# Edge-message stage of layer 2: node and edge features joined in one buffer with a single first-layer matmul, a split-bf16 message bias, and reordered steps in the edge and node phases

A Trainium2 kernel in raw Bass, reviewed for correctness before it was run.

## The reference

~~~python
import numpy as np
import jax
import jax.numpy as jnp
def _softmax(x, axis=-1):
    return jax.nn.softmax(x, axis=axis)
def _gelu(x):
    return jax.nn.gelu(x, approximate=True)
def _silu(x):
    return jax.nn.silu(x)
def _sigmoid(x):
    return jax.nn.sigmoid(x)
def _layernorm(x, axis=-1, eps=1e-05):
    m = jnp.mean(x, axis=axis, keepdims=True)
    v = jnp.var(x, axis=axis, keepdims=True)
    return (x - m) / jnp.sqrt(v + eps)
def _scatter_add(tgt, idx, src, axis=0):
    return tgt.at[idx].add(src)
def _segment_sum(src, seg, n):
    return jax.ops.segment_sum(src, seg, n)
kernel_name = 'mk_gnn_preln_d2_gnn_r64_4edf25'
def setup_inputs(seed: int=0):
    np.random.seed(seed)
    _w = jnp.asarray
    def _rec_inputs():
        import jax
        import jax.numpy as jnp
        _gk = jax.random.key(seed)
        x = -0.000202 + 1 * jax.random.normal(jax.random.fold_in(_gk, 1), (100000, 64), jnp.float32)
        src = jax.random.randint(jax.random.fold_in(_gk, 2), (25000,), 0, 100000, jnp.int32)
        dst = jnp.minimum((100000 * jax.random.uniform(jax.random.fold_in(_gk, 3), (25000,)) ** 2.0).astype(jnp.int32), 99999)
        _o = jnp.argsort(dst, stable=True)
        src = src[_o]
        dst = dst[_o]
        edge_attr_32 = -5.3897e-05 + 0.999841 * jax.random.normal(jax.random.fold_in(_gk, 12), (25000, 32), jnp.float32)
        return (x, src, dst, edge_attr_32)
    x, src, dst, edge_attr_32 = _rec_inputs()
    def _L0_gnn_setup():
        import jax, jax.numpy as jnp
        import numpy as np
        N_NODES = 100000
        N_EDGES = 25000
        IN_FEAT = 64
        OUT_FEAT = 64
        key = jax.random.key(seed)
        k1, k2, k3, k4, k5 = jax.random.split(key, 5)
        h = jax.random.normal(k1, (N_NODES, IN_FEAT), dtype=jnp.float32)
        src = jax.random.randint(k2, (N_EDGES,), 0, N_NODES, dtype=jnp.int32)
        dst = jax.random.randint(k3, (N_EDGES,), 0, N_NODES, dtype=jnp.int32)
        W = jax.random.normal(k4, (OUT_FEAT, 2 * IN_FEAT), dtype=jnp.float32) * (1.0 / np.sqrt(2 * IN_FEAT))
        b = jax.random.normal(k5, (OUT_FEAT,), dtype=jnp.float32) * 0.01
        return {'h': h, 'src': src, 'dst': dst, 'W': W, 'b': b}
    _L0_gnn_all = _L0_gnn_setup()
    _L0_gnn_in = {k: v for k, v in _L0_gnn_all.items() if k in ('W', 'b')}
    del _L0_gnn_all
    def _L1_gnn_setup():
        import jax, jax.numpy as jnp
        import numpy as np
        N_NODES, N_EDGES = (50000, 12500)
        NODE_DIM, EDGE_DIM, HIDDEN, NUM_LAYERS = (64, 32, 64, 2)
        IN_MSG = NODE_DIM + EDGE_DIM
        IN_UPD = NODE_DIM + HIDDEN
        key = jax.random.key(seed)
        ks = jax.random.split(key, 12)
        def w(k, shape, fan_in):
            return jax.random.normal(k, shape, jnp.float32) * (1.0 / np.sqrt(fan_in))
        return {'node_features': jax.random.normal(ks[0], (N_NODES, NODE_DIM), jnp.float32), 'edge_features': jax.random.normal(ks[1], (N_EDGES, EDGE_DIM), jnp.float32), 'msg_w1': w(ks[2], (NUM_LAYERS, IN_MSG, HIDDEN), IN_MSG), 'msg_b1': w(ks[3], (NUM_LAYERS, HIDDEN), IN_MSG), 'msg_w2': w(ks[4], (NUM_LAYERS, HIDDEN, HIDDEN), HIDDEN), 'msg_b2': w(ks[5], (NUM_LAYERS, HIDDEN), HIDDEN), 'upd_w1': w(ks[6], (IN_UPD, HIDDEN), IN_UPD), 'upd_b1': w(ks[7], (HIDDEN,), IN_UPD), 'upd_w2': w(ks[8], (HIDDEN, NODE_DIM), HIDDEN), 'upd_b2': w(ks[9], (NODE_DIM,), HIDDEN), 'src': jax.random.randint(ks[10], (N_EDGES,), 0, N_NODES, dtype=jnp.int32), 'dst': jax.random.randint(ks[11], (N_EDGES,), 0, N_NODES, dtype=jnp.int32)}
    _L1_gnn_all = _L1_gnn_setup()
    _L1_gnn_in = {k: v for k, v in _L1_gnn_all.items() if k in ('msg_w1', 'msg_b1', 'msg_w2', 'msg_b2', 'upd_w1', 'upd_b1', 'upd_w2', 'upd_b2')}
    del _L1_gnn_all
    return {'x': x, 'src': src, 'dst': dst, 'edge_attr_32': edge_attr_32, 'L0_gnn_W': _L0_gnn_in['W'], 'L0_gnn_b': _L0_gnn_in['b'], 'L1_gnn_msg_w1': _L1_gnn_in['msg_w1'], 'L1_gnn_msg_b1': _L1_gnn_in['msg_b1'], 'L1_gnn_msg_w2': _L1_gnn_in['msg_w2'], 'L1_gnn_msg_b2': _L1_gnn_in['msg_b2'], 'L1_gnn_upd_w1': _L1_gnn_in['upd_w1'], 'L1_gnn_upd_b1': _L1_gnn_in['upd_b1'], 'L1_gnn_upd_w2': _L1_gnn_in['upd_w2'], 'L1_gnn_upd_b2': _L1_gnn_in['upd_b2']}
def reference(x, src, dst, edge_attr_32, L0_gnn_W, L0_gnn_b, L1_gnn_msg_w1, L1_gnn_msg_b1, L1_gnn_msg_w2, L1_gnn_msg_b2, L1_gnn_upd_w1, L1_gnn_upd_b1, L1_gnn_upd_w2, L1_gnn_upd_b2):
    import jax
    import jax.numpy as jnp
    def _L0_gnn_ref(h, src, dst, W, b):
        import jax, jax.numpy as jnp
        import numpy as np
        N_NODES = 100000
        N_EDGES = 25000
        IN_FEAT = 64
        OUT_FEAT = 64
        N = h.shape[0]
        msgs = h[src]
        sums = jax.ops.segment_sum(msgs, dst, num_segments=N)
        deg = jax.ops.segment_sum(jnp.ones((src.shape[0],), h.dtype), dst, num_segments=N)
        h_N = sums / jnp.maximum(deg, 1.0)[:, None]
        h_total = jnp.concatenate([h, h_N], axis=1)
        return h_total @ W.T + b
    def _L1_gnn_ref(node_features, edge_features, msg_w1, msg_b1, msg_w2, msg_b2, upd_w1, upd_b1, upd_w2, upd_b2, src, dst):
        import jax, jax.numpy as jnp
        import numpy as np
        N_NODES, N_EDGES = (50000, 12500)
        NODE_DIM, EDGE_DIM, HIDDEN, NUM_LAYERS = (64, 32, 64, 2)
        IN_MSG = NODE_DIM + EDGE_DIM
        IN_UPD = NODE_DIM + HIDDEN
        n_nodes = node_features.shape[0]
        combined = jnp.concatenate([node_features[src], edge_features], axis=-1)
        msg = jnp.zeros((combined.shape[0], msg_w2.shape[-1]), combined.dtype)
        for l in range(msg_w1.shape[0]):
            h = jax.nn.relu(combined @ msg_w1[l] + msg_b1[l])
            msg = msg + (h @ msg_w2[l] + msg_b2[l])
        agg = jax.ops.segment_sum(msg, dst, num_segments=n_nodes)
        deg = jax.ops.segment_sum(jnp.ones((dst.shape[0],), msg.dtype), dst, num_segments=n_nodes)
        agg = agg / (deg[:, None] + 1e-08)
        comb2 = jnp.concatenate([node_features, agg], axis=-1)
        return jax.nn.relu(comb2 @ upd_w1 + upd_b1) @ upd_w2 + upd_b2
    h = jnp.maximum(_layernorm(x, axis=-1), 0.0)
    x = x + _L0_gnn_ref(h, src, dst, L0_gnn_W, L0_gnn_b)
    h = jnp.maximum(_layernorm(x, axis=-1), 0.0)
    x = x + _L1_gnn_ref(h, edge_attr_32, L1_gnn_msg_w1, L1_gnn_msg_b1, L1_gnn_msg_w2, L1_gnn_msg_b2, L1_gnn_upd_w1, L1_gnn_upd_b1, L1_gnn_upd_w2, L1_gnn_upd_b2, src, dst)
    return x
_drawn_inputs = setup_inputs
def setup_inputs(seed=0):
    import zlib
    import numpy as np
    out = dict(_drawn_inputs(seed))
    spreads = {}
    factors = {'L0_gnn_b': 6.54}
    for name, (base, spread) in spreads.items():
        noise = np.random.default_rng([zlib.crc32(name.encode()), seed]).standard_normal(out[name].shape)
        drawn = base * np.exp(spread * noise) if base else spread * noise
        out[name] = jnp.asarray(drawn.astype(out[name].dtype))
    for name, factor in factors.items():
        out[name] = (out[name] * factor).astype(out[name].dtype)
    return out
~~~

## The kernel before

This version passed the check below.

Parts that the change does not touch are left out, as marked.

~~~python
import concourse.bass as bass
from concourse import mybir
from collections import namedtuple
from contextlib import ExitStack
FP32 = mybir.dt.float32
I32 = mybir.dt.int32
BF16 = mybir.dt.bfloat16
ALU = mybir.AluOpType
ACT = mybir.ActivationFunctionType
AX = mybir.AxisListType
def gnn_program(nc, x, src, dst, edge_attr, gnn_w, gnn_b, msg_w1, msg_b1, msg_w2, msg_b2,
                upd_w1, upd_b1, upd_w2, upd_b2, out):
    N, D = x.shape
    E = src.shape[0]
    DE = edge_attr.shape[1]
    P = 128
    G = 16
    CHUNK = P * G
    NFULL = N // CHUNK
    STEPS = NFULL + 1
    PREST = (N - NFULL * CHUNK) // G
    assert PREST * G + NFULL * CHUNK == N
    Q = 4
    T = STEPS * Q
    assert (T - Q) * P < E <= T * P
    EPAD = T * P
    TF = E // P
    EREST = E - TF * P
    H = T // 2
    UNROLL = 4
    assert STEPS % UNROLL == 1
    GD = G * D
    QD = Q * D
    NBLK = GD // P
    R1 = D + 1
    EPS = 1e-5
    SENT = 1 << 17
    x1_d = nc.dram_tensor("x1_scratch", (N + EPAD, D), FP32, kind="Internal").ap()
    agg_d = nc.dram_tensor("agg_scratch", (N + EPAD, D), FP32, kind="Internal").ap()
    ctx = ExitStack()
    with ctx:
        def sb(name, shape, dt=FP32):
            return ctx.enter_context(nc.sbuf_tensor(name, shape, dt))
        def pb(name, cols):
            return ctx.enter_context(nc.psum_tensor(name, [P, cols], FP32))
        def sem(name):
            return ctx.enter_context(nc.semaphore(name))
# ... lines 48 to 58 left out
        dst_f = sb("dst_f", [P, T])
        next_f = sb("next_f", [P, T])
        spare_f = sb("spare_f", [P, T])
        spare_i = sb("spare_i", [P, T], I32)
        dst_pair = sb("dst_pair", [P, T, 2])
        w_raw = sb("w_raw", [P, 2, P])
        w_bd = sb("w_bd", [P, 2, P])
        u1_bd = sb("u1_bd", [P, P])
        u2_bd = sb("u2_bd", [P, P])
        w1h = sb("w1h", [P, 2, P])
        w1e = sb("w1e", [P, Q, P])
        w2 = sb("w2", [P, D])
        w2t = sb("w2t", [D, P])
        u1b = sb("u1b", [D, D])
        w2u = sb("w2u", [P, D])
        b2c = sb("b2c", [D, 2])
        b2sum = sb("b2sum", [D, P])
        b2u = sb("b2u", [1, Q, D])
        b1c = sb("b1c", [P, 1])
        ub1c = sb("ub1c", [P, 1])
        brow = sb("brow", [1, 2, D])
        left = sb("left", [1, 2, D])
        parts = sb("parts", [1, 2, 3, NBLK, D], BF16)
        bias3 = sb("bias3", [3, 2, NBLK * D], BF16)
        first_i = sb("first_i", [1, STEPS + 1], I32)
        first_f = sb("first_f", [1, STEPS])
        chunk_i = sb("chunk_i", [1, STEPS], I32)
# ... lines 86 to 101 left out
        stats = sb("stats", [P, 3, G + Q])
        stat = stats[:, :, 0:G]
        state = stats[:, :, G:G + Q]
        eps = sb("eps", [P, 1])
        cols = [sb(f"cols{k}", [P, Q, 2]) for k in range(2)]
        same = [sb(f"same{k}", [P, Q, 2, P]) for k in range(2)]
        msg = [sb(f"msg{k}", [P, Q, R1]) for k in range(2)]
        run = [sb(f"run{k}", [P, Q, R1]) for k in range(2)]
        rdeg = sb("rdeg", [P, 2 * Q])
        ea = [sb(f"ea{k}", [P, Q * DE]) for k in range(UNROLL)]
        eaT = [sb(f"eaT{k}", [P, P]) for k in range(2)]
        res = [sb(f"res{k}", [P, GD]) for k in range(2)]
        hid = [sb(f"hid{k}", [P, Q * P]) for k in range(2)]
        psD = pb("psD", 512)
        psT = [pb(f"psT{k}", 512) for k in range(2)]
        psY = pb("psY", 1024)
        psE = pb("psE", 512)
        psR = pb("psR", 512)
        psH = pb("psH", 512)
        def wait(eng, s, value):
# ... lines 122 to 144 left out
        pool_const = sem("pool_const")
        rows_conv = sem("rows_conv")
        idxT = sem("idxT")
        prep = sem("prep")
        w_prep = sem("w_prep")
        w_pe = sem("w_pe")
        bias_loaded = sem("bias_loaded")
        bias_split = sem("bias_split")
        bias_moved = sem("bias_moved")
        need0_ready = sem("need0_ready")
        need1_ready = sem("need1_ready")
        x1_landed = sem("x1_landed")
        agg_landed = sem("agg_landed")
        run_filled = sem("run_filled")
        idx_ready = sem("idx_ready")
        agg_zeroed = sem("agg_zeroed")
        a_x = sems("a_x", UNROLL)
        a_gath = sems("a_gath", UNROLL)
        a_stored = sems("a_stored", UNROLL)
# ... lines 164 to 169 left out
        b_scat = sems("b_scat", UNROLL)
        b_stored = sems("b_stored", UNROLL)
        def stage(prefix, names):
            return namedtuple(prefix, names)(*(sem(f"{prefix}_{n}") for n in names))
        LN = ["sum", "xc", "sq", "ss", "std", "rstd", "h"]
        SEG = ["cols", "dstb", "same", "msg", "run_pe", "run", "deg", "rdeg", "rows"]
        ad = stage("ad", LN + ["tr0", "tr1", "hT0", "hT1", "y0", "y1", "x1_0", "x1"])
        ae = stage("ae", LN + SEG + ["tr", "hT", "w"])
        bd = stage("bd", LN + ["tr0", "tr1", "hT0", "hT1", "p0", "p1", "r0", "r1", "y0", "y1", "out0", "out"])
        be = stage("be", LN + SEG + ["tr", "hT", "eatr", "eaT", "hid_pe", "hid", "w"])
        fills = [(zeros, 0.0), (u1_bd, 0.0), (u2_bd, 0.0), (w1h, 0.0), (w1e, 0.0), (ones, 1.0), (eps, EPS), (ones3, 1.0)]
        FILLED_W = 4
        FILLED_ALL = FILLED_W + len(fills)
        RUN_FILLED = 3
        WA_DMAS = 4
        WB_DMAS = 2 * (2 + 2 + 2) + 2 * Q + 3
        block = ctx.enter_context(nc.Block())
        def node_chunk(t, i):
            return t[bass.ds(i * CHUNK, CHUNK), :].rearrange("(p g) d -> p (g d)", p=P)
        def node_rest(t):
            return t[NFULL * CHUNK:N, :].rearrange("(p g) d -> p (g d)", p=PREST)
        @block.sync
        def _(sp):
            def load_rows(k, v, first):
                n = E - first
# ... lines 195 to 202 left out
                sp.dma_start(rows_i[k][full - H:full - H + 1, P:P + rest],
                             v[first + full * P:first + n].rearrange("(q c) -> q c", q=1)
                             ).then_inc(rows_loaded[k], 16)
            def load_layer2():
                sp.wait_ge(filled, FILLED_ALL)
                for a in range(2):
                    lo = a * D
                    sp.dma_start(u1_bd[lo:lo + D, lo:lo + D], upd_w1[0:D, :]).then_inc(wb_loaded, 16)
                    sp.dma_start(u2_bd[lo:lo + D, lo:lo + D], upd_w2[:, :]).then_inc(wb_loaded, 16)
                    for layer in range(2):
                        sp.dma_start(w1h[lo:lo + D, a, layer * D:(layer + 1) * D], msg_w1[layer, 0:D, :]
                                     ).then_inc(wb_loaded, 16)
                    sp.dma_start(ub1c[lo:lo + D, :], upd_b1.rearrange("(f o) -> f o", o=1)).then_inc(wb_loaded, 16)
                    sp.dma_start(b2c[:, a:a + 1], msg_b2[a, :].rearrange("(f o) -> f o", o=1)
                                 ).then_inc(wb_loaded, 16)
                for q in range(Q):
                    for layer in range(2):
                        sp.dma_start(w1e[q * DE:(q + 1) * DE, q, layer * D:(layer + 1) * D],
                                     msg_w1[layer, D:D + DE, :]).then_inc(wb_loaded, 16)
                sp.dma_start(w2[:, :], msg_w2.rearrange("l f o -> (l f) o")).then_inc(wb_loaded, 16)
                sp.dma_start(u1b[:, :], upd_w1[D:2 * D, :]).then_inc(wb_loaded, 16)
                sp.dma_start(b1c[:, :], msg_b1.rearrange("l (f o) -> (l f) o", o=1)).then_inc(wb_loaded, 16)
            def load_x(t, i, k, u, landed):
                if isinstance(i, int) and i == STEPS - 1:
                    sp.dma_start(xin[u][0:PREST, :], node_rest(t)).then_inc(landed[u], 16)
                else:
                    sp.dma_start(xin[u][:, :], node_chunk(t, i)).then_inc(landed[u], 16)
            def store_x(of, t, i, u, stored):
                if isinstance(i, int) and i == STEPS - 1:
                    sp.dma_start(node_rest(t), of[0:PREST, :]).then_inc(stored[u], 16)
                else:
                    sp.dma_start(node_chunk(t, i), of[:, :]).then_inc(stored[u], 16)
            load_rows(0, src, 0)
            load_x(x, 0, 0, 0, a_x)
# ... lines 237 to 253 left out
            def step_a(i, k, u):
                if real(i):
                    if real(i + 3):
                        wait(sp, ad.y1, i)
                        load_x(x, i + 3, k + (u + 3) // UNROLL, (u + 3) % UNROLL, a_x)
                    if isinstance(i, int) and i == 0:
                        sp.wait_ge(filled, FILLED_ALL)
                    if isinstance(i, int) and i == STEPS - 1:
                        sp.dma_start(node_rest(agg_d), zeros[0:PREST, :]).then_inc(agg_zeroed, 16)
                    else:
                        sp.dma_start(node_chunk(agg_d, i), zeros[:, :]).then_inc(agg_zeroed, 16)
                    sp.dma_start(x1_d[bass.ds(N + i * (Q * P), Q * P), :].rearrange("(p q) d -> p (q d)", p=P),
                                 zeros[:, 0:QD]).then_inc(a_spare[u], 16)
                if real(i - 2):
                    sp.wait_ge(a_spare[(u + 2) % UNROLL], 16 * (k + (u - 2) // UNROLL + 1))
                    sp.wait_ge(a_stored[(u + 2) % UNROLL], 16 * (k + (u - 2) // UNROLL + 1))
                    sp.sem_inc(x1_landed, 1)
                if real(i - 1):
                    sp.wait_ge(ad.x1, i)
                    store_x(res[(u + 1) % 2], x1_d, i - 1, (u - 1) % UNROLL, a_stored)
                if isinstance(i, int) and i == 2:
                    load_layer2()
            steps(sp, step_a, lag=2)
            for u in range(UNROLL):
                sp.wait_ge(a_scat[u], 16 * Q * ((STEPS - 1 - u) // UNROLL + 1))
            def step_ea(i, k, u):
                wait(sp, be.eatr, i - UNROLL + 1)
                if isinstance(i, int) and i == STEPS - 1:
                    e0 = i * Q * P
                    nf = TF - i * Q
                    sp.dma_start(ea[u][:, 0:nf * DE].rearrange("p (q c) -> p q c", c=DE),
                                 edge_attr[e0:e0 + nf * P, :].rearrange("(q p) c -> p q c", p=P)
                                 ).then_inc(b_ea[u], 16)
                    sp.dma_start(ea[u][0:EREST, nf * DE:(nf + 1) * DE], edge_attr[e0 + nf * P:E, :]
                                 ).then_inc(b_ea[u], 16)
                else:
                    sp.dma_start(ea[u][:, :].rearrange("p (q c) -> p q c", c=DE),
                                 edge_attr[bass.ds(i * (Q * P), Q * P), :].rearrange("(q p) c -> p q c", p=P)
                                 ).then_inc(b_ea[u], 16)
            steps(sp, step_ea)
            sp.wait_ge(need1_ready, 5)
            def load_agg(i, s):
                sp.wait_ge(agg_landed, sp.value_load(need[0:1, 1, bass.ds(i, 1)], min_val=1, max_val=STEPS))
                if isinstance(i, int) and i == STEPS - 1:
                    sp.dma_start(agg[s][0:PREST, :], node_rest(agg_d)).then_inc(b_agg[s], 16)
                else:
# ... lines 300 to 302 left out
            def step_b(i, k, u):
                if real(i + 1):
                    wait(sp, bd.p1, i)
                    load_agg(i + 1, (u + 1) % 2)
                if real(i - 1):
                    sp.wait_ge(bd.out, i)
                if real(i + 3):
                    load_x(x1_d, i + 3, k + (u + 3) // UNROLL, (u + 3) % UNROLL, b_x)
# ... lines 311 to 315 left out
        def norm_sum(dve, s, i, xv, st):
            wait(dve, s.xc, i)
            nc.vector.tensor_reduce(st[:, 0, :], xv, AX.X, ALU.add).then_inc(s.sum, 1)
        def norm_center(dve, s, i, xv, st, centered):
            n = xv.shape[1]
            wait(dve, s.h, i - 1)
            dve.wait_ge(s.sum, i + 1)
            nc.vector.scalar_tensor_tensor(out=centered[:, :].rearrange("p (g d) -> p g d", d=D),
                                           in0=st[:, 0, :].unsqueeze(2).to_broadcast([P, n, D]), scalar=-1.0 / D,
                                           in1=xv, op0=ALU.mult, op1=ALU.add).then_inc(s.xc, 1)
        def norm_square(act, s, i, centered, squared):
            act.wait_ge(s.xc, i + 1)
            wait(act, s.ss, i)
            nc.scalar.activation(squared[:, :], centered[:, :], ACT.Square, scale=D ** -0.5).then_inc(s.sq, 1)
        def norm_var(dve, s, i, squared, st):
            dve.wait_ge(s.sq, i + 1)
            nc.vector.tensor_reduce(st[:, 1, :], squared[:, :].rearrange("p (g d) -> p g d", d=D), AX.X,
                                    ALU.add).then_inc(s.ss, 1)
        def norm_std(act, s, i, st):
            act.wait_ge(s.ss, i + 1)
            nc.scalar.activation(st[:, 1, :], st[:, 1, :], ACT.Sqrt, bias=eps[:, 0:1]).then_inc(s.std, 1)
        def norm_rstd(dve, s, i, st):
            dve.wait_ge(s.std, i + 1)
            nc.vector.reciprocal(st[:, 2, :], st[:, 1, :]).then_inc(s.rstd, 1)
        def norm_relu(dve, s, i, centered, st, to, done=None):
            n = st.shape[2]
            dve.wait_ge(s.rstd, i + 1)
            nc.vector.scalar_tensor_tensor(out=to[:, :].rearrange("p (g d) -> p g d", d=D),
                                           in0=centered[:, :].rearrange("p (g d) -> p g d", d=D), scalar=0.0,
                                           in1=st[:, 2, :].unsqueeze(2).to_broadcast([P, n, D]),
                                           op0=ALU.max, op1=ALU.mult).then_inc(done or s.h, 1)
        def transposes(to, of, n, done):
            for j in range(n):
                last = nc.tensor.transpose(to[:, j * P:(j + 1) * P], of[:, j * P:(j + 1) * P], ident[:, :])
            last.then_inc(done, 1)
        def dst_columns(i, b):
            return nc.vector.tensor_copy(cols[b][:, :, :], dst_pair[:, bass.ds(i * Q, Q), :])
        def dst_rows(pe, s, i, b):
            pe.wait_ge(s.cols, i + 1)
            wait(pe, s.same, i)
            for q in range(Q):
                last = nc.tensor.transpose(psD[:, q * P:(q + 1) * P], cols[b][:, q, 0:1].to_broadcast([P, P]),
                                           ident[:, :])
            last.then_inc(s.dstb, 1)
        def dst_compare(dve, s, i, b):
            dve.wait_ge(s.dstb, i + 1)
            wait(dve, s.run_pe, Q * (i - 1))
            nc.vector.tensor_tensor(
                same[b][:, :, :, :],
                psD[:, :].rearrange("p (q o e) -> p q o e", q=Q, o=1).to_broadcast([P, Q, 2, P]),
                cols[b][:, :, :].unsqueeze(3).to_broadcast([P, Q, 2, P]), ALU.is_equal).then_inc(s.same, 1)
        def dst_sums(pe, s, i, b, tiles=range(Q)):
            pe.wait_ge(s.same, i + 1)
            pe.wait_ge(s.msg, i + 1)
            for q in tiles:
# ... lines 371 to 373 left out
                nc.tensor.matmul(to, same[b][:, q, 0, :], msg[b][:, q, :], start=True, stop=False)
                nc.tensor.matmul(to, same[b][:, q, 1, :], before, start=False, stop=True).then_inc(s.run_pe, 1)
        def dst_sums_out(act, s, i, b, tiles):
            wait(act, s.rows, i - 1)
            for q in tiles:
                act.wait_ge(s.run_pe, i * Q + q + 1)
                nc.scalar.copy(run[b][:, q, :], psR[:, q * R1:(q + 1) * R1]).then_inc(s.run, 1)
        def dst_rows_out(dve, s, i, b, op, by):
            dve.wait_ge(s.run, (i + 1) * Q)
# ... lines 383 to 386 left out
            nc.vector.tensor_tensor(edge_rows[:, bass.ds(i * QD, QD)].rearrange("p (q d) -> p q d", d=D),
                                    run[b][:, :, 0:D], rdeg[:, Q:2 * Q].unsqueeze(2).to_broadcast([P, Q, D]),
                                    ALU.mult).then_inc(s.rows, 1)
        @block.gpsimd
        def _(pool):
            nc.gpsimd.memset(ident[:, :], 1.0).then_inc(pool_const, 1)
            nc.gpsimd.memset(sel[:, :], 1.0).then_inc(pool_const, 1)
            nc.gpsimd.iota(spare_i[:, :], [[P, T]], base=N, channel_multiplier=1).then_inc(pool_const, 1)
# ... lines 395 to 442 left out
        def _(dve):
# ... lines 444 to 471 left out
            dve.wait_ge(idxT, 2)
            nc.vector.tensor_copy(dst_f[:, :], psE[:, 0:T]).then_inc(prep, 1)
            nc.vector.tensor_copy(dst_pair[:, :, 0], psE[:, 0:T]).then_inc(prep, 1)
            dve.wait_ge(idxT, 3)
            nc.vector.tensor_copy(next_f[:, :], psR[:, 0:T]).then_inc(prep, 1)
# ... lines 477 to 481 left out
            nc.vector.tensor_tensor(next_f[:, :], next_f[:, :], dst_f[:, :], ALU.not_equal).then_inc(prep, 1)
            nc.vector.tensor_tensor(dst_f[:, :], dst_f[:, :], spare_f[:, :], ALU.subtract).then_inc(prep, 1)
            dve.wait_ge(prep, 9)
            nc.vector.tensor_tensor(dst_f[:, :], dst_f[:, :], next_f[:, :], ALU.mult).then_inc(prep, 1)
# ... lines 486 to 488 left out
            nc.vector.tensor_copy(w_bd[:, :, :], psT[0][:, 0:2 * P].rearrange("p (a c) -> p a c", a=2)
                                  ).then_inc(w_prep, 1)
            def needs_of_x1():
                nc.vector.tensor_copy(first_i[:, 0:STEPS], dst_pair[0:1, 0:T:Q, 0]).then_inc(need0_ready, 1)
# ... lines 493 to 509 left out
                nc.vector.tensor_scalar(need[:, 1, :], need_f[:, :], 1.0, None, ALU.max).then_inc(need1_ready, 1)
            def weights_layer2():
                dve.wait_ge(wb_loaded, 16 * WB_DMAS)
                nc.vector.tensor_tensor(b2sum[:, :], b2c[:, 0:1].to_broadcast([D, P]),
                                        b2c[:, 1:2].to_broadcast([D, P]), ALU.add).then_inc(w_prep, 1)
                dve.wait_ge(w_pe, 2)
                nc.vector.tensor_copy(w2t[:, :], psT[1][0:D, 0:P]).then_inc(w_prep, 1)
                dve.wait_ge(w_pe, 3)
                nc.vector.tensor_copy(w2u[:, :], psY[:, 0:D]).then_inc(w_prep, 1)
                nc.vector.tensor_copy(b2u[:, :, :], psY[0:1, D:2 * D].unsqueeze(1).to_broadcast([1, Q, D])
                                      ).then_inc(w_prep, 1)
            def edge_view(i):
                return edge_rows[:, bass.ds(i * QD, QD)].rearrange("p (q d) -> p q d", d=D)
            def node_view(u):
                return xin[u][:, :].rearrange("p (g d) -> p g d", d=D)
            def sums_a(i, k, u):
                if real(i):
                    dve.wait_ge(a_x[u], 16 * (k + 1))
                    norm_sum(dve, ad, i, node_view(u), stat)
                    dve.wait_ge(a_gath[u], 16 * Q * (k + 1))
# ... lines 530 to 538 left out
            def step_a(i, k, u):
# ... lines 540 to 543 left out
                columns(ae, i, b)
                if real(i + 1):
                    norm_var(dve, ad, i + 1, sq, stat)
                    norm_var(dve, ae, i + 1, sqe, state)
                if real(i - 3):
                    dst_rows_out(dve, ae, i - 3, 1 - b, ALU.max, 1.0)
                if real(i + 1):
                    norm_rstd(dve, ae, i + 1, stats)
                    wait(dve, ad.tr1, i)
                    norm_relu(dve, ae, i + 1, xc[1 - b], stat, h[1 - b], ad.h)
                    wait(dve, ae.tr, i)
                    norm_relu(dve, ae, i + 1, xce[1 - b], state, he[1 - b])
                sums_a(i + 2, k + (u + 2) // UNROLL, (u + 2) % UNROLL)
                if isinstance(i, int) and i == 2:
                    needs_of_x1()
            steps(dve, step_a, lead=2, lag=3)
            weights_layer2()
            needs_of_agg()
            def sums_be(i, k, u):
                if real(i):
                    dve.wait_ge(b_gath[u], 16 * Q * (k + 1))
# ... lines 565 to 568 left out
            def step_be(i, k, u):
                b = u % 2
                columns(be, i, b)
                if real(i + 1):
                    norm_var(dve, be, i + 1, sqe, state)
                center_be(i + 2, b)
                if real(i - 1):
                    dst_compare(dve, be, i - 1, 1 - b)
                if real(i + 1):
                    norm_rstd(dve, be, i + 1, state)
                    wait(dve, be.tr, i)
                    norm_relu(dve, be, i + 1, xce[1 - b], state, he[1 - b])
                sums_be(i + 3, k + (u + 3) // UNROLL, (u + 3) % UNROLL)
                if real(i - 3):
                    dst_rows_out(dve, be, i - 3, 1 - b, ALU.add, 1e-8)
            steps(dve, step_be, lead=3, lag=3)
            def sums_bd(i, k, u):
                if real(i):
                    dve.wait_ge(b_x[u], 16 * (k + 1))
                    norm_sum(dve, bd, i, node_view(u), stat)
            def center_bd(i, u):
                if real(i):
                    norm_center(dve, bd, i, node_view(u), stat, xc[u % 2])
            def finish_bd(i, u, half):
                if real(i):
                    cols_of = slice(half * 512, (half + 1) * 512)
                    dve.wait_ge((bd.y0, bd.y1)[half], i + 1)
                    nc.vector.tensor_tensor(res[u % 2][:, cols_of], psY[:, cols_of], xin[u][:, cols_of], ALU.add
                                            ).then_inc((bd.out0, bd.out)[half], 1)
            def step_bd(i, k, u):
                center_bd(i + 1, (u + 1) % UNROLL)
                if real(i - 1):
                    wait(dve, b_stored[(u + 1) % UNROLL], 16 * (k + (u - 3) // UNROLL + 1))
                finish_bd(i - 1, (u - 1) % UNROLL, 0)
                sums_bd(i + 2, k + (u + 2) // UNROLL, (u + 2) % UNROLL)
                if real(i + 1):
                    norm_var(dve, bd, i + 1, sq, stat)
                finish_bd(i - 1, (u - 1) % UNROLL, 1)
                if real(i + 1):
                    norm_rstd(dve, bd, i + 1, stat)
                    wait(dve, bd.tr1, i)
                    norm_relu(dve, bd, i + 1, xc[(u + 1) % 2], stat, h[(u + 1) % 2])
            steps(dve, step_bd, lead=2, lag=1)
        @block.scalar
        def _(act):
            def node_square(s, i, b):
                if real(i):
                    norm_square(act, s, i, xc[b], sq)
            def edge_square(s, i, b):
                if real(i):
                    norm_square(act, s, i, xce[b], sqe)
# ... lines 620 to 623 left out
            def x1_out(i, u, half):
                act.wait_ge((ad.y0, ad.y1)[half], i + 1)
                nc.scalar.copy(res[u % 2][:, half * 512:(half + 1) * 512], psY[:, half * 512:(half + 1) * 512]
                               ).then_inc((ad.x1_0, ad.x1)[half], 1)
            def msg_a(i, b):
                act.wait_ge(ae.w, i + 1)
# ... lines 630 to 634 left out
            def step_a(i, k, u):
                b = u % 2
                if real(i):
                    wait(act, ad.y1, i - 1)
                    transposed_out(ad, i, b, 0)
                    transposed_out(ad, i, b, 1)
                    act.wait_ge(ae.tr, i + 1)
                    wait(act, ae.w, i - 1)
                    nc.scalar.copy(hTe[b][:, :], psE[:, 0:QD]).then_inc(ae.hT, 1)
                if real(i - 2):
                    dst_sums_out(act, ae, i - 2, b, range(0, 1))
# ... lines 646 to 655 left out
                if real(i + 1):
                    act.wait_ge(ad.ss, i + 2)
                    norm_std(act, ae, i + 1, stats)
                if real(i - 1):
                    x1_out(i - 1, (u - 1) % UNROLL, 1)
                if real(i - 2):
                    dst_sums_out(act, ae, i - 2, b, range(3, 4))
            steps(act, step_a, lead=1, lag=2)
            def step_be(i, k, u):
                b = u % 2
                if real(i + 1):
                    norm_std(act, be, i + 1, state)
                if real(i):
                    act.wait_ge(be.eatr, i + 1)
                    wait(act, be.hid_pe, i - 1)
                    nc.scalar.copy(hTe[b][:, :], psE[:, 0:QD]).then_inc(be.hT, 1)
                if real(i - 2):
                    dst_sums_out(act, be, i - 2, b, range(0, 1))
                if real(i):
                    nc.scalar.copy(eaT[b][:, :], psE[:, QD:QD + P]).then_inc(be.eaT, 1)
                if real(i - 2):
                    dst_sums_out(act, be, i - 2, b, range(1, 2))
                edge_square(be, i + 2, b)
                if real(i - 1):
                    act.wait_ge(be.hid_pe, i)
                    wait(act, be.w, i - 2)
                    nc.scalar.activation(hid[1 - b][:, :], psH[:, :], ACT.Relu, bias=b1c[:, 0:1]
                                         ).then_inc(be.hid, 1)
                if real(i - 2):
                    dst_sums_out(act, be, i - 2, b, range(2, 3))
# ... lines 686 to 693 left out
            def step_bd(i, k, u):
                b = u % 2
                if real(i):
                    wait(act, bd.p1, i - 1)
                    for half in range(2):
                        transposed_out(bd, i, b, half)
# ... lines 700 to 702 left out
                if real(i):
                    for half in range(2):
                        act.wait_ge((bd.p0, bd.p1)[half], i + 1)
                        wait(act, (bd.y0, bd.y1)[half], i)
                        nc.scalar.activation(hid[half][:, :], psP[half][:, :], ACT.Relu, bias=ub1c[:, 0:1]
                                             ).then_inc((bd.r0, bd.r1)[half], 1)
            steps(act, step_bd, lead=1)
        @block.tensor
        def _(pe):
            pe.wait_ge(pool_const, 6)
            for k, to in enumerate((psH, psE, psR)):
                pe.wait_ge(rows_conv, k + 1)
                for a in range(2):
                    last = nc.tensor.transpose(to[:, a * H:(a + 1) * H], rows_f[k][:, a * P:(a + 1) * P],
                                               ident[0:H, 0:H])
                last.then_inc(idxT, 1)
            pe.wait_ge(wa_loaded, 16 * WA_DMAS)
            for half in range(2):
                last = nc.tensor.transpose(psT[0][:, half * P:(half + 1) * P], w_raw[:, half, :], ident[:, :])
            last.then_inc(w_pe, 1)
            pe.wait_ge(w_prep, 1)
            pe.wait_ge(idx_ready, 2)
# ... lines 725 to 736 left out
            def by_nodes(s, i, half, source, weights, bias, ready, done, read, add=None):
# ... lines 738 to 743 left out
                for j in range(4):
                    last = nc.tensor.matmul(to[:, j * P:(j + 1) * P], source[:, j * P:(j + 1) * P], weights,
                                            start=False, stop=j == 3)
                last.then_inc(done, 1)
            pe.wait_ge(bias_moved, 16 * 6)
            def step_a(i, k, u):
                b = u % 2
                if real(i):
                    norm_transposes(ad, i, b)
                    pe.wait_ge(ae.h, i + 1)
                    wait(pe, ae.hT, i)
                    transposes(psE[:, 0:QD], he[b], 2, ae.tr)
                if real(i - 2):
                    dst_sums(pe, ae, i - 2, b, range(0, 1))
                if real(i - 1):
                    pe.wait_ge(ae.hT, i)
                    wait(pe, ae.msg, i - 1)
                    for j in range(2):
                        last = nc.tensor.matmul(psH[:, j * P:(j + 1) * P], hTe[1 - b][:, j * P:(j + 1) * P],
                                                w_bd[:, 1, :], start=True, stop=True)
                    last.then_inc(ae.w, 1)
                if real(i - 2):
                    dst_sums(pe, ae, i - 2, b, range(1, 2))
# ... lines 767 to 772 left out
                        dst_sums(pe, ae, i - 2, b, range(2 + half, 3 + half))
                    if real(i) and half == 0:
                        dst_rows(pe, ae, i, b)
            steps(pe, step_a, lag=2)
            weights_layer2()
            def step_be(i, k, u):
                b = u % 2
                if real(i):
                    pe.wait_ge(be.h, i + 1)
                    wait(pe, be.eaT, i)
                    transposes(psE[:, 0:QD], he[b], 2, be.tr)
                    pe.wait_ge(b_ea[u], 16 * (k + (2 if isinstance(i, int) and i == STEPS - 1 else 1)))
                    transposes(psE[:, QD:QD + P], ea[u], 1, be.eatr)
                if real(i - 2):
                    dst_sums(pe, be, i - 2, b, range(0, 1))
                if real(i - 1):
                    pe.wait_ge(be.eaT, i)
                    pe.wait_ge(be.hT, i)
                    wait(pe, be.hid, i - 1)
                    for a in range(2):
                        nc.tensor.matmul(psH[:, a * QD:(a + 1) * QD], w1h[:, a, :], hTe[1 - b][:, :], start=a == 0,
                                         stop=False)
                if real(i - 2):
                    dst_sums(pe, be, i - 2, b, range(1, 2))
                if real(i - 1):
                    for q in range(Q):
                        at = ((q % 2) * 2 + q // 2) * P
                        last = nc.tensor.matmul(psH[:, at:at + P], w1e[:, q, :], eaT[1 - b][:, :], start=False,
                                                stop=q == Q - 1)
                    last.then_inc(be.hid_pe, 1)
                if real(i - 2):
                    dst_sums(pe, be, i - 2, b, range(2, 3))
                if real(i):
                    dst_rows(pe, be, i, b)
                if real(i - 1):
                    wait(pe, be.msg, i - 1)
                    nc.tensor.matmul(psY[:, 0:QD], ones[0:1, :], b2u[0:1, :, :], start=True, stop=False)
                    pe.wait_ge(be.hid, i)
                    for q in range(Q):
                        at = ((q % 2) * 2 + q // 2) * P
                        last = nc.tensor.matmul(psY[:, q * D:(q + 1) * D], hid[1 - b][:, at:at + P], w2u[:, :],
                                                start=False, stop=q == Q - 1)
                    last.then_inc(be.w, 1)
                if real(i - 2):
                    dst_sums(pe, be, i - 2, b, range(3, 4))
            steps(pe, step_be, lag=2)
            def step_bd(i, k, u):
                b = u % 2
                if real(i):
                    norm_transposes(bd, i, b)
                if real(i - 1):
                    for half in range(2):
                        by_nodes(bd, i - 1, half, hid[half], u2_bd[:, :], 1, (bd.r0, bd.r1)[half],
                                 (bd.y0, bd.y1)[half], (bd.out0, bd.out)[half])
                if real(i):
                    pe.wait_ge(b_agg[b], 16 * (k * 2 + u // 2 + 1))
                    for half in range(2):
                        pe.wait_ge((bd.hT0, bd.hT1)[half], i + 1)
                        wait(pe, (bd.r0, bd.r1)[half], i)
                        nc.tensor.matmul(psP[half][:, :], u1_bd[:, :], hT[b][:, half * 512:(half + 1) * 512],
                                         start=True, stop=False)
                        for j in range(4):
                            at = half * 512 + j * P
                            last = nc.tensor.matmul(psP[half][:, j * P:(j + 1) * P], agg[b][:, at:at + P],
                                                    ident[:, :], start=False, stop=j == 3)
                        last.then_inc((bd.p0, bd.p1)[half], 1)
            steps(pe, step_bd, lag=1)
_INS = ['x', 'src', 'dst', 'edge_attr_32', 'L0_gnn_W', 'L0_gnn_b', 'L1_gnn_msg_w1', 'L1_gnn_msg_b1',
        'L1_gnn_msg_w2', 'L1_gnn_msg_b2', 'L1_gnn_upd_w1', 'L1_gnn_upd_b1', 'L1_gnn_upd_w2', 'L1_gnn_upd_b2']
def kernel(**inputs):
# ... lines 843 to 848 left out
    for name in _INS:
        a = _np.ascontiguousarray(inputs[name])
        arrays[f"in_{name}"] = a
        args.append(nc.dram_tensor(f"in_{name}", a.shape, _mybir.dt.from_np(a.dtype), kind="ExternalInput").ap())
    shape = inputs['x'].shape
    args.append(nc.dram_tensor("out", shape, _mybir.dt.float32, kind="ExternalOutput").ap())
# ... lines 855 to 858 left out
~~~

## The change

The layer-2 message stage now builds the concatenated input [normalised node row | edge attributes] directly in a four-deep buffer `comb`. It transposes the four tiles into one PSUM bank and applies both first-layer weight matrices with one K=96 matmul, replacing the block-diagonal `w1h`/`w1e` path. The folded message bias becomes three bf16 parts fed through `ones3`, like the existing node biases. `dst_rows` moves earlier on the tensor engine and `sums_bd` earlier on the vector engine, so that engines waiting on them can start sooner.

~~~diff
--- before.py
+++ after.py
@@ -30,8 +30,9 @@
     UNROLL = 4
     assert STEPS % UNROLL == 1
     GD = G * D
     QD = Q * D
+    C = D + DE
     NBLK = GD // P
     R1 = D + 1
     EPS = 1e-5
     SENT = 1 << 17
@@ -64,17 +65,18 @@
         w_raw = sb("w_raw", [P, 2, P])
         w_bd = sb("w_bd", [P, 2, P])
         u1_bd = sb("u1_bd", [P, P])
         u2_bd = sb("u2_bd", [P, P])
-        w1h = sb("w1h", [P, 2, P])
-        w1e = sb("w1e", [P, Q, P])
+        w1 = sb("w1", [C, P])
         w2 = sb("w2", [P, D])
         w2t = sb("w2t", [D, P])
         u1b = sb("u1b", [D, D])
         w2u = sb("w2u", [P, D])
         b2c = sb("b2c", [D, 2])
         b2sum = sb("b2sum", [D, P])
-        b2u = sb("b2u", [1, Q, D])
+        b2u = sb("b2u", [1, 2, D])
+        b2u_parts = sb("b2u_parts", [1, 3, Q, D], BF16)
+        b2u3 = sb("b2u3", [3, QD], BF16)
         b1c = sb("b1c", [P, 1])
         ub1c = sb("ub1c", [P, 1])
         brow = sb("brow", [1, 2, D])
         left = sb("left", [1, 2, D])
@@ -107,10 +109,9 @@
         same = [sb(f"same{k}", [P, Q, 2, P]) for k in range(2)]
         msg = [sb(f"msg{k}", [P, Q, R1]) for k in range(2)]
         run = [sb(f"run{k}", [P, Q, R1]) for k in range(2)]
         rdeg = sb("rdeg", [P, 2 * Q])
-        ea = [sb(f"ea{k}", [P, Q * DE]) for k in range(UNROLL)]
-        eaT = [sb(f"eaT{k}", [P, P]) for k in range(2)]
+        comb = [sb(f"comb{k}", [P, Q, C]) for k in range(UNROLL)]
         res = [sb(f"res{k}", [P, GD]) for k in range(2)]
         hid = [sb(f"hid{k}", [P, Q * P]) for k in range(2)]
         psD = pb("psD", 512)
         psT = [pb(f"psT{k}", 512) for k in range(2)]
@@ -150,8 +151,10 @@
         w_pe = sem("w_pe")
         bias_loaded = sem("bias_loaded")
         bias_split = sem("bias_split")
         bias_moved = sem("bias_moved")
+        b2u_split = sem("b2u_split")
+        b2u_moved = sem("b2u_moved")
         need0_ready = sem("need0_ready")
         need1_ready = sem("need1_ready")
         x1_landed = sem("x1_landed")
         agg_landed = sem("agg_landed")
@@ -175,15 +178,15 @@
         SEG = ["cols", "dstb", "same", "msg", "run_pe", "run", "deg", "rdeg", "rows"]
         ad = stage("ad", LN + ["tr0", "tr1", "hT0", "hT1", "y0", "y1", "x1_0", "x1"])
         ae = stage("ae", LN + SEG + ["tr", "hT", "w"])
         bd = stage("bd", LN + ["tr0", "tr1", "hT0", "hT1", "p0", "p1", "r0", "r1", "y0", "y1", "out0", "out"])
-        be = stage("be", LN + SEG + ["tr", "hT", "eatr", "eaT", "hid_pe", "hid", "w"])
-        fills = [(zeros, 0.0), (u1_bd, 0.0), (u2_bd, 0.0), (w1h, 0.0), (w1e, 0.0), (ones, 1.0), (eps, EPS), (ones3, 1.0)]
+        be = stage("be", LN + SEG + ["tr", "hT", "hid_pe", "hid", "w"])
+        fills = [(zeros, 0.0), (u1_bd, 0.0), (u2_bd, 0.0), (ones, 1.0), (eps, EPS), (ones3, 1.0)]
         FILLED_W = 4
         FILLED_ALL = FILLED_W + len(fills)
         RUN_FILLED = 3
         WA_DMAS = 4
-        WB_DMAS = 2 * (2 + 2 + 2) + 2 * Q + 3
+        WB_DMAS = 2 * (2 + 1 + 2) + 3
         block = ctx.enter_context(nc.Block())
         def node_chunk(t, i):
             return t[bass.ds(i * CHUNK, CHUNK), :].rearrange("(p g) d -> p (g d)", p=P)
         def node_rest(t):
@@ -208,18 +211,12 @@
                 for a in range(2):
                     lo = a * D
                     sp.dma_start(u1_bd[lo:lo + D, lo:lo + D], upd_w1[0:D, :]).then_inc(wb_loaded, 16)
                     sp.dma_start(u2_bd[lo:lo + D, lo:lo + D], upd_w2[:, :]).then_inc(wb_loaded, 16)
-                    for layer in range(2):
-                        sp.dma_start(w1h[lo:lo + D, a, layer * D:(layer + 1) * D], msg_w1[layer, 0:D, :]
-                                     ).then_inc(wb_loaded, 16)
+                    sp.dma_start(w1[:, lo:lo + D], msg_w1[a, :, :]).then_inc(wb_loaded, 16)
                     sp.dma_start(ub1c[lo:lo + D, :], upd_b1.rearrange("(f o) -> f o", o=1)).then_inc(wb_loaded, 16)
                     sp.dma_start(b2c[:, a:a + 1], msg_b2[a, :].rearrange("(f o) -> f o", o=1)
                                  ).then_inc(wb_loaded, 16)
-                for q in range(Q):
-                    for layer in range(2):
-                        sp.dma_start(w1e[q * DE:(q + 1) * DE, q, layer * D:(layer + 1) * D],
-                                     msg_w1[layer, D:D + DE, :]).then_inc(wb_loaded, 16)
                 sp.dma_start(w2[:, :], msg_w2.rearrange("l f o -> (l f) o")).then_inc(wb_loaded, 16)
                 sp.dma_start(u1b[:, :], upd_w1[D:2 * D, :]).then_inc(wb_loaded, 16)
                 sp.dma_start(b1c[:, :], msg_b1.rearrange("l (f o) -> (l f) o", o=1)).then_inc(wb_loaded, 16)
             def load_x(t, i, k, u, landed):
@@ -273,22 +270,24 @@
                     store_x(res[(u + 1) % 2], x1_d, i - 1, (u - 1) % UNROLL, a_stored)
                 if isinstance(i, int) and i == 2:
                     load_layer2()
             steps(sp, step_a, lag=2)
+            sp.wait_ge(b2u_split, 5)
+            for part in range(3):
+                sp.dma_start(b2u3[part:part + 1, :], b2u_parts[0:1, part, :, :].rearrange("p q d -> p (q d)")
+                             ).then_inc(b2u_moved, 16)
             for u in range(UNROLL):
                 sp.wait_ge(a_scat[u], 16 * Q * ((STEPS - 1 - u) // UNROLL + 1))
             def step_ea(i, k, u):
-                wait(sp, be.eatr, i - UNROLL + 1)
+                wait(sp, be.tr, i - UNROLL + 1)
                 if isinstance(i, int) and i == STEPS - 1:
                     e0 = i * Q * P
                     nf = TF - i * Q
-                    sp.dma_start(ea[u][:, 0:nf * DE].rearrange("p (q c) -> p q c", c=DE),
-                                 edge_attr[e0:e0 + nf * P, :].rearrange("(q p) c -> p q c", p=P)
+                    sp.dma_start(comb[u][:, 0:nf, D:C], edge_attr[e0:e0 + nf * P, :].rearrange("(q p) c -> p q c", p=P)
                                  ).then_inc(b_ea[u], 16)
-                    sp.dma_start(ea[u][0:EREST, nf * DE:(nf + 1) * DE], edge_attr[e0 + nf * P:E, :]
-                                 ).then_inc(b_ea[u], 16)
+                    sp.dma_start(comb[u][0:EREST, nf, D:C], edge_attr[e0 + nf * P:E, :]).then_inc(b_ea[u], 16)
                 else:
-                    sp.dma_start(ea[u][:, :].rearrange("p (q c) -> p q c", c=DE),
+                    sp.dma_start(comb[u][:, :, D:C],
                                  edge_attr[bass.ds(i * (Q * P), Q * P), :].rearrange("(q p) c -> p q c", p=P)
                                  ).then_inc(b_ea[u], 16)
             steps(sp, step_ea)
             sp.wait_ge(need1_ready, 5)
@@ -336,13 +335,14 @@
             nc.scalar.activation(st[:, 1, :], st[:, 1, :], ACT.Sqrt, bias=eps[:, 0:1]).then_inc(s.std, 1)
         def norm_rstd(dve, s, i, st):
             dve.wait_ge(s.std, i + 1)
             nc.vector.reciprocal(st[:, 2, :], st[:, 1, :]).then_inc(s.rstd, 1)
+        def rows(t):
+            return t[:, :].rearrange("p (g d) -> p g d", d=D)
         def norm_relu(dve, s, i, centered, st, to, done=None):
             n = st.shape[2]
             dve.wait_ge(s.rstd, i + 1)
-            nc.vector.scalar_tensor_tensor(out=to[:, :].rearrange("p (g d) -> p g d", d=D),
-                                           in0=centered[:, :].rearrange("p (g d) -> p g d", d=D), scalar=0.0,
+            nc.vector.scalar_tensor_tensor(out=to, in0=rows(centered), scalar=0.0,
                                            in1=st[:, 2, :].unsqueeze(2).to_broadcast([P, n, D]),
                                            op0=ALU.max, op1=ALU.mult).then_inc(done or s.h, 1)
         def transposes(to, of, n, done):
             for j in range(n):
@@ -515,10 +515,17 @@
                 dve.wait_ge(w_pe, 2)
                 nc.vector.tensor_copy(w2t[:, :], psT[1][0:D, 0:P]).then_inc(w_prep, 1)
                 dve.wait_ge(w_pe, 3)
                 nc.vector.tensor_copy(w2u[:, :], psY[:, 0:D]).then_inc(w_prep, 1)
-                nc.vector.tensor_copy(b2u[:, :, :], psY[0:1, D:2 * D].unsqueeze(1).to_broadcast([1, Q, D])
-                                      ).then_inc(w_prep, 1)
+                nc.vector.tensor_copy(b2u[:, 0, :], psY[0:1, D:2 * D]).then_inc(w_prep, 1)
+                for part in range(3):
+                    of = b2u[:, min(part, 1):min(part, 1) + 1, :]
+                    dve.wait_ge(*((b2u_split, 2 * part) if part else (w_prep, 5)))
+                    nc.vector.tensor_copy(b2u_parts[:, part, :, :], of.to_broadcast([1, Q, D])).then_inc(b2u_split, 1)
+                    if part < 2:
+                        dve.wait_ge(b2u_split, 2 * part + 1)
+                        nc.vector.tensor_tensor(b2u[:, 1:2, :], of, b2u_parts[:, part, 0:1, :], ALU.subtract
+                                                ).then_inc(b2u_split, 1)
             def edge_view(i):
                 return edge_rows[:, bass.ds(i * QD, QD)].rearrange("p (q d) -> p q d", d=D)
             def node_view(u):
                 return xin[u][:, :].rearrange("p (g d) -> p g d", d=D)
@@ -549,11 +556,11 @@
                     dst_rows_out(dve, ae, i - 3, 1 - b, ALU.max, 1.0)
                 if real(i + 1):
                     norm_rstd(dve, ae, i + 1, stats)
                     wait(dve, ad.tr1, i)
-                    norm_relu(dve, ae, i + 1, xc[1 - b], stat, h[1 - b], ad.h)
+                    norm_relu(dve, ae, i + 1, xc[1 - b], stat, rows(h[1 - b]), ad.h)
                     wait(dve, ae.tr, i)
-                    norm_relu(dve, ae, i + 1, xce[1 - b], state, he[1 - b])
+                    norm_relu(dve, ae, i + 1, xce[1 - b], state, rows(he[1 - b]))
                 sums_a(i + 2, k + (u + 2) // UNROLL, (u + 2) % UNROLL)
                 if isinstance(i, int) and i == 2:
                     needs_of_x1()
             steps(dve, step_a, lead=2, lag=3)
@@ -575,10 +582,10 @@
                 if real(i - 1):
                     dst_compare(dve, be, i - 1, 1 - b)
                 if real(i + 1):
                     norm_rstd(dve, be, i + 1, state)
-                    wait(dve, be.tr, i)
-                    norm_relu(dve, be, i + 1, xce[1 - b], state, he[1 - b])
+                    wait(dve, be.tr, i + 2 - UNROLL)
+                    norm_relu(dve, be, i + 1, xce[1 - b], state, comb[(u + 1) % UNROLL][:, :, 0:D])
                 sums_be(i + 3, k + (u + 3) // UNROLL, (u + 3) % UNROLL)
                 if real(i - 3):
                     dst_rows_out(dve, be, i - 3, 1 - b, ALU.add, 1e-8)
             steps(dve, step_be, lead=3, lag=3)
@@ -596,19 +603,19 @@
                     nc.vector.tensor_tensor(res[u % 2][:, cols_of], psY[:, cols_of], xin[u][:, cols_of], ALU.add
                                             ).then_inc((bd.out0, bd.out)[half], 1)
             def step_bd(i, k, u):
                 center_bd(i + 1, (u + 1) % UNROLL)
+                sums_bd(i + 2, k + (u + 2) // UNROLL, (u + 2) % UNROLL)
                 if real(i - 1):
                     wait(dve, b_stored[(u + 1) % UNROLL], 16 * (k + (u - 3) // UNROLL + 1))
                 finish_bd(i - 1, (u - 1) % UNROLL, 0)
-                sums_bd(i + 2, k + (u + 2) // UNROLL, (u + 2) % UNROLL)
                 if real(i + 1):
                     norm_var(dve, bd, i + 1, sq, stat)
                 finish_bd(i - 1, (u - 1) % UNROLL, 1)
                 if real(i + 1):
                     norm_rstd(dve, bd, i + 1, stat)
                     wait(dve, bd.tr1, i)
-                    norm_relu(dve, bd, i + 1, xc[(u + 1) % 2], stat, h[(u + 1) % 2])
+                    norm_relu(dve, bd, i + 1, xc[(u + 1) % 2], stat, rows(h[(u + 1) % 2]))
             steps(dve, step_bd, lead=2, lag=1)
         @block.scalar
         def _(act):
             def node_square(s, i, b):
@@ -665,15 +672,13 @@
                 b = u % 2
                 if real(i + 1):
                     norm_std(act, be, i + 1, state)
                 if real(i):
-                    act.wait_ge(be.eatr, i + 1)
+                    act.wait_ge(be.tr, i + 1)
                     wait(act, be.hid_pe, i - 1)
-                    nc.scalar.copy(hTe[b][:, :], psE[:, 0:QD]).then_inc(be.hT, 1)
+                    nc.scalar.copy(hT[b][0:C, 0:Q * P], psT[b][0:C, :]).then_inc(be.hT, 1)
                 if real(i - 2):
                     dst_sums_out(act, be, i - 2, b, range(0, 1))
-                if real(i):
-                    nc.scalar.copy(eaT[b][:, :], psE[:, QD:QD + P]).then_inc(be.eaT, 1)
                 if real(i - 2):
                     dst_sums_out(act, be, i - 2, b, range(1, 2))
                 edge_square(be, i + 2, b)
                 if real(i - 1):
@@ -778,44 +783,37 @@
             def step_be(i, k, u):
                 b = u % 2
                 if real(i):
                     pe.wait_ge(be.h, i + 1)
-                    wait(pe, be.eaT, i)
-                    transposes(psE[:, 0:QD], he[b], 2, be.tr)
                     pe.wait_ge(b_ea[u], 16 * (k + (2 if isinstance(i, int) and i == STEPS - 1 else 1)))
-                    transposes(psE[:, QD:QD + P], ea[u], 1, be.eatr)
+                    wait(pe, be.hT, i - 1)
+                    for q in range(Q):
+                        last = nc.tensor.transpose(psT[b][0:C, q * P:(q + 1) * P], comb[u][:, q, :], ident[:, :])
+                    last.then_inc(be.tr, 1)
                 if real(i - 2):
                     dst_sums(pe, be, i - 2, b, range(0, 1))
                 if real(i - 1):
-                    pe.wait_ge(be.eaT, i)
                     pe.wait_ge(be.hT, i)
                     wait(pe, be.hid, i - 1)
-                    for a in range(2):
-                        nc.tensor.matmul(psH[:, a * QD:(a + 1) * QD], w1h[:, a, :], hTe[1 - b][:, :], start=a == 0,
-                                         stop=False)
+                    nc.tensor.matmul(psH[:, :], w1[:, :], hT[1 - b][0:C, 0:Q * P], start=True, stop=True
+                                     ).then_inc(be.hid_pe, 1)
                 if real(i - 2):
                     dst_sums(pe, be, i - 2, b, range(1, 2))
-                if real(i - 1):
-                    for q in range(Q):
-                        at = ((q % 2) * 2 + q // 2) * P
-                        last = nc.tensor.matmul(psH[:, at:at + P], w1e[:, q, :], eaT[1 - b][:, :], start=False,
-                                                stop=q == Q - 1)
-                    last.then_inc(be.hid_pe, 1)
+                if real(i):
+                    dst_rows(pe, be, i, b)
                 if real(i - 2):
                     dst_sums(pe, be, i - 2, b, range(2, 3))
-                if real(i):
-                    dst_rows(pe, be, i, b)
                 if real(i - 1):
                     wait(pe, be.msg, i - 1)
-                    nc.tensor.matmul(psY[:, 0:QD], ones[0:1, :], b2u[0:1, :, :], start=True, stop=False)
+                    nc.tensor.matmul(psY[:, 0:QD], ones3[:, :], b2u3[:, :], start=True, stop=False)
                     pe.wait_ge(be.hid, i)
                     for q in range(Q):
-                        at = ((q % 2) * 2 + q // 2) * P
-                        last = nc.tensor.matmul(psY[:, q * D:(q + 1) * D], hid[1 - b][:, at:at + P], w2u[:, :],
+                        last = nc.tensor.matmul(psY[:, q * D:(q + 1) * D], hid[1 - b][:, q * P:(q + 1) * P], w2u[:, :],
                                                 start=False, stop=q == Q - 1)
                     last.then_inc(be.w, 1)
                 if real(i - 2):
                     dst_sums(pe, be, i - 2, b, range(3, 4))
+            pe.wait_ge(b2u_moved, 16 * 3)
             steps(pe, step_be, lag=2)
             def step_bd(i, k, u):
                 b = u % 2
                 if real(i):
~~~

## The check

The check is the build for the chip, then a run in the instruction-level simulator with its race detector on. The run must end, and the outputs must be finite and agree with the reference within bounds. The ways it can end:

A. it passes
B. a data race: two accesses to the same memory (SBUF, PSUM or DRAM) that nothing orders, a PSUM bank conflict among them
C. a semaphore race: a wait that different increments can meet, or an increment or clear that is not ordered with a wait and can change what the wait sees
D. deadlock or hang: instructions wait on each other for ever, whether the build finds the cycle, the simulator stops, or the run times out
E. NaN or inf turns up in an output or on the way
F. wrong values: finite, but they differ from the reference by more than the check allows
G. a read of memory that was never written or still holds another tile's data, or an access out of bounds
H. the build refuses the kernel: no space, an operand or instruction that the hardware rules do not allow, or a check of the builder such as low-precision accumulation
I. the chip stops the program with an error

## The review, before the run

Numbers used: STEPS=49, T=196, TF=195, EREST=40, C=96, UNROLL=4.

**`comb` (least trusted place).** There are two writers, the SP DMA into `[:, :, D:C]` and the DVE `norm_relu` into `[:, :, 0:D]`, and one reader, the PE transposes.
- SP reuse: `wait(sp, be.tr, i - UNROLL + 1)` asks for i-3, so transpose i-4, the last user of this slot, is done.
- DVE reuse: it writes step i+1 after `wait(dve, be.tr, i + 2 - UNROLL)`, that is be.tr ≥ i-2, so transpose i-3 is done. Correct.
- PE waits for both `be.h` ≥ i+1 and `b_ea[u]`. At i=48 (u=0, k=12), 12 earlier loads plus two make 14 = k+2.
- The two writers are unordered but touch disjoint bytes. Only a detector that merges strided ranges would object.
- Rows 40..127 of q=3 at step 48 keep step 44's edge attributes, so they are written and finite.

**`psT`.** PE writes bank b after `wait(pe, be.hT, i - 1)`, so ACT's copy of i-2 is done. The bank ACT may still read is the other one. The earlier DVE read of `psT[1]` for `w2t` is ordered before phase BE through `w_prep`, `b2u_split`, SP and `b2u_moved`. Entering BD, PE has already waited for be.hT ≥ 49.

**`hT`.** ACT overwrites slot b after be.hid_pe ≥ i-1, so matmul i-2 has finished. Phase A's readers ended before ACT passed its last `x1_out` wait on ad.y1. Before BD, ACT has waited for be.hid_pe ≥ 49.

**`psH`, `hid`, layout.** `w1[:, lo:lo + D]` takes `msg_w1[a]`, 96×64, with rows in the reference's concatenation order. `psH` columns are now q*P, and the second matmul reads `hid` at q*P, so dropping the old permutation is consistent. Output is 512 fp32 columns, one bank. K=96 and M=96 both start at partition 0.

**Bias split.**
- `w_prep` runs w_bd 1, b2sum 2, w2t 3, w2u 4, b2u 5, matching the wait for 5.
- `b2u_split` runs copy 1, subtract 2, copy 3, subtract 4, copy 5. The waits are 1, 2, 3, 4 on DVE and 5 on SP.
- Three DMAs give `b2u_moved` 48, which PE waits for in full.
- Three bf16 parts keep roughly fp32 accuracy. The bf16 start matmul followed by fp32 accumulation follows the existing node-bias scheme.

**Weight loads.** Each `a` issues five DMAs, so 10+3=13 = `WB_DMAS`. `w1` is fully loaded and needs no fill. `FILLED_ALL` follows `len(fills)`.

**Moved `dst_rows`.** In PE step i it needs be.cols ≥ i+1 and be.same ≥ i, which is DVE step i's `dst_compare(i-1)`. That needs be.dstb ≥ i and be.run_pe ≥ 4(i-2), both finished by PE step i-1. The DVE work ahead of it, `norm_var(i+1)`, needs ACT's square from step i-1. Nothing waits for the sums of q=2 or q=3 that now follow, so there is no cycle.

**ACT/PE cycle in BE.** `hT` copy i needs transposes i, issued first in PE step i. The q=1 sum waits for ACT's q=0 copy, which comes after that copy. `hid(i-1)` needs hid_pe ≥ i, which is issued before q=1. Closed.

**Moved `sums_bd(i+2)`.** Its load is issued in SP step i-1 after bd.out ≥ i-1 (DVE step i-1) and bd.p1 ≥ i-1 (PE step i-2). It does not need `finish_bd(i-1)`, so hoisting it is safe. `norm_sum` still waits for bd.xc ≥ i+2, so `stat[:, 0, :]` is not overwritten early.

**SP's new wait.** DVE and PE need nothing from SP between its last A step and the bias DMAs, so the wait on `b2u_split` resolves.

**Space.** SBUF grows by about 2 KiB per partition on an estimated 170 KiB, below the roughly 208 KiB that the Trainium skill's SBUF page calls usable. PSUM is unchanged at 8 banks. The semaphore count is unchanged, two out and two in.

The remaining doubt is code not shown, such as a name colliding with `rows`, and how finely the detector resolves strided writes.

A 0.87, B 0.04, C 0.01, D 0.02, E 0.01, F 0.02, G 0.01, H 0.02, I 0.00

Forecast: A

## The result

The version passed the check.

## Why

The run shows only that build, simulation and comparison passed. No run with a wait removed is shown, so the ordering arguments are read from the code and every slip below is not run.

**The four-deep `comb` ring.** At step i, DVE fills the slot of i+1, last used by i-3. `wait(dve, be.tr, i + 2 - UNROLL)` asks for i-2 increments, so transposes 0 to i-3 are done. The DMA of step i reuses the slot of i-4, and `wait(sp, be.tr, i - UNROLL + 1)` asks for i-3, so transposes 0 to i-4 are done. One less in the DMA's wait would let its write meet the transposes still reading that slot. The DVE write has a second guard: `dst_compare`, earlier in the same step, waits for `be.dstb` ≥ i, which PE posts behind the transposes of i-1. PE waits for both producers, `be.h` and `b_ea[u]`. In the last step `b_ea[0]` has had 12 earlier loads and two new ones, which is the k+2 = 14 that PE asks for. The two producers write `0:D` and `D:C`, which share no byte.

**The last, partial step.** TF is 195, so `nf` is 3 and the tail DMA writes rows 0 to 39 of tile 3. Rows 40 to 127 keep edge attributes loaded at step 44, so the transpose reads written, finite memory.

**`psT` and `hT`.** Before bank b is written, `wait(pe, be.hT, i - 1)` means copies 0 to i-2 are done, and i-2 used the same bank. Before `hT[b]` is overwritten, `wait(act, be.hid_pe, i - 1)` means matmul i-2 has read it. Phase A used these buffers too. ACT leaves phase A only after `x1_out` waited for the last `ad.y1`, so the matmuls reading `hT` are done.

**The layout.** `w1[:, lo:lo + D]` holds `msg_w1[a]` with node rows above edge rows, the order in `comb`. `psH` columns now lie at q*P, and the second matmul reads `hid` at q*P. Changing one without the other would have permuted tiles and given wrong values.

**The bias chain.** `b2u_split` counts copy, subtract, copy, subtract, copy. DVE waits for 1, 2, 3 and 4, and SP for 5. The Trainium skill's page "VectorE: DVE Perf Modes" says the pipeline drain does not make a same-engine read-after-write safe, so these waits are needed. Three DMAs bring `b2u_moved` to 48. The `w_prep` wait for 5 also covers the DVE reads of `psY`, so PE's first `psY` write of this phase follows them.

The place of those DMAs matters. In SP's code they come before `steps(sp, step_ea)`; in PE's code the wait for 48 comes before `step_be`. Had the DMAs followed `step_ea`, SP at step 4 would wait for `be.tr` ≥ 1, which PE increments only after the wait for 48, whose DMAs would stand behind SP's own wait. Neither could go on.

**Moved steps.** `sums_bd(i + 2)` waits for `bd.xc` ≥ i+2, supplied by `center_bd(i + 1)`, which still stands above it in the same queue. One line higher and DVE would wait for its own later instruction. `dst_rows` at PE step i needs `be.same` ≥ i. The comparison that supplies it needs `be.dstb` ≥ i and `be.run_pe` ≥ 4(i-2), both from PE step i-1 or earlier.

**Weight loads.** Each `a` issues five DMAs, and three follow, so 13 matches `WB_DMAS`.

The evidence does not settle how much margin the numerical bounds leave, nor whether the change is faster. Some helpers, such as `columns` and the `be` message step, are left out above.

## On a chip

No chip run is shown, so real timing and precision on silicon stay open. The Trainium skill's PSUM page says two engines meeting in one bank and quadrant raise an error and may corrupt data; the visible `psT` and `psY` waits appear to prevent that, but this rests on the code and the simulator alone.

## The review in hindsight

The forecast was right. Its least trusted place, the `comb` ring, was counted correctly from both writers: i-3 for the DMA and i-2 for DVE, each compared with the step that last used the slot. It did not note that DVE's earlier `be.dstb` wait already covers the DVE write. The two listed doubts about the detector and the name `rows` were closed by the pass.

Two statements were looser than they should be. "Nothing waits for the sums of q=2 or q=3 that now follow" is too broad: ACT's `dst_sums_out` for `range(2, 3)` waits for the q=2 sum, and later comparisons wait for all four. What holds, and what the argument needs, is that nothing `dst_rows` waits on in that step depends on them, as far as the code shown goes.

"an estimated 170 KiB" has no derivation, since many allocations are left out. Only the growth of about 2 KiB is countable from the diff (9216 bytes added, 7168 removed).

The review also did not say that moving `sums_bd` depends on its staying below `center_bd`, though it cited the `bd.xc` wait.

## What to carry to other kernels

When a buffer gets deeper and gains a second writer, work out for each writer which step last used the slot, and compare that with the number its wait asks for; check that the reader waits for every writer. When a step moves within an engine's queue, list what it waits for and confirm that each supplier still stands earlier or on an engine that can reach it. When a chain runs on one VectorE queue, keep a semaphore between dependent instructions, and match each wait value to the numbered increments.
